# A change to a kernel

A Trainium2 kernel in raw Bass. Each change is traced through the code before it is run; then its result is given, and at the end why.

## The inputs

From the reference program:

~~~python
kernel_name = 'mk_macaron_d1_jaxref_r4_01ad4f'
~~~

The reference program's inputs, by name, type and shape:

~~~text
L0_attn_hidden_states: float32 [2, 2048, 256]
L0_attn_Wq: float32 [512, 256]
L0_attn_bq: float32 [512]
L0_attn_Wk: float32 [512, 256]
L0_attn_bk: float32 [512]
L0_attn_Wv: float32 [512, 256]
L0_attn_bv: float32 [512]
L0_attn_Wo: float32 [256, 512]
L0_attn_bo: float32 [256]
L0_ffn_w_gate: float32 [704, 256]
L0_ffn_w_up: float32 [704, 256]
L0_ffn_w_down: float32 [256, 704]
~~~

## The kernel

This version passes the check below. Parts that the changes do not touch are left out, as marked.

~~~python
from contextlib import ExitStack
import numpy as np
import concourse.bass as bass
from concourse import mybir
F32 = mybir.dt.float32
F32R = mybir.dt.float32r
ALU = mybir.AluOpType
ACT = mybir.ActivationFunctionType
AX_X = mybir.AxisListType.X
P = 128
BLOCK = 16
SIX = 6.0
# ... lines 13 to 16 left out
def between(c, first, last):
    return first <= c <= last if isinstance(c, int) else True
def macaron_kernel(nc, x_in, wq, bq, wk, bk, wv, bv, wo, bo, w_gate, w_up, w_down, out):
    T, D = x_in.shape
    I = w_gate.shape[0]
    E = wq.shape[0]
    B = 2
    S = T // B
    NT = T // P
    NS = S // P
    KD = D // P
    KE = E // P
    G = 2 * I
    GT = G // P
    Z = I + D
    ZB = Z // BLOCK
    HB = I // BLOCK
    HK = I // P
    HR = I - HK * P
    NG = S // 512
    QT = 4
# ... lines 38 to 43 left out
    SCORES_ALONE = {HQ - 1: (7,), NQ - 1: (5, 9, 13)}
    PR = 4
    VW = 2 * D + 2
# ... lines 47 to 53 stand in the diff
    ctx = ExitStack()
    with ctx:
        def sb(name, shape, dt=F32, at=ctx):
            return at.enter_context(nc.sbuf_tensor(name, shape, dt))
        def ps(name, shape):
            return ctx.enter_context(nc.psum_tensor(name, shape, F32))
        def sem(name):
            return ctx.enter_context(nc.semaphore(name))
# ... lines 62 to 65 left out
        wd_hl = sb("wd_hl", [P, HK + 1, 2 * D], F32R)
# ... lines 67 to 85 left out
        c_up = sb("c_up", [P, ZB])
        c_neg = sb("c_neg", [P, ZB])
        ffn = ExitStack()
        z = sb("z", [P, Z], at=ffn)
        y = sb("y", [P, Z], at=ffn)
        yabs_sb = sb("yabs_sb", [P, Z], at=ffn)
        rounded = sb("rounded", [P, Z], at=ffn)
        grid = sb("grid", [P, Z], at=ffn)
        zq = sb("zq", [P, Z + HR], at=ffn)
        amax = sb("amax", [P, ZB], at=ffn)
        s_up = sb("s_up", [P, ZB], at=ffn)
        s_inv = sb("s_inv", [P, ZB], at=ffn)
        s_neg = sb("s_neg", [P, 2, ZB], at=ffn)
        T_hi = sb("T_hi", [P, 2, HK + 1 + KD, P], F32R, at=ffn)
        T_lo = sb("T_lo", [P, 2, HK + KD, P], F32R, at=ffn)
        silu = sb("silu", [P, I], at=ffn)
# ... lines 102 to 111 left out
        wraw = sb("wraw", [P, NW * I], at=ffn)
        wy = sb("wy", [P, 2, I], at=ffn)
        wrnd = sb("wrnd", [P, I], at=ffn)
        wgrid = sb("wgrid", [P, 2, I], at=ffn)
        wst = sb("wst", [P, KD, P], at=ffn)
        wsm = sb("wsm", [P, 4, NW * HB], at=ffn)
# ... lines 118 to 145 left out
        bank2 = ps("bank2", [P, 2, 512])
# ... lines 147 to 150 left out
        out_banks = (bank5[:, 3, :], bank5[:, 4, :], bank2[:, 0, :], bank_b[:])
# ... lines 152 to 154 left out
        yabs = flat5[:, 3 * 512:3 * 512 + Z]
        dn = bank_b[:, 0:D]
        dn_last = bank4[:, 1, 0:D]
        wabs = (flat5[:, 3 * 512:3 * 512 + I], bank2[:].rearrange("p a n -> p (a n)")[:, 0:I])
        m_bank = bank4[:, 2, :]
        woT_bank = (bank_b[:], bank2[:, 0, :])
# ... lines 161 to 163 left out
        bq_sum = bank2[:, 0, 0:1 + KD]
        bq_row = xjunk[0:1].rearrange("p a d -> p (a d)")[:, 0:D + 1]
        ident_set, ident_done, half_set, neg_set = (sem("ident_set"), sem("ident_done"), sem("half_set"),
                                                    sem("neg_set"))
        gate_in, mixed_in, up_in, wd_in = sem("gate_in"), sem("mixed_in"), sem("up_in"), sem("wd_in")
        qk_in, wv_in, wo_in, b_in = sem("qk_in"), sem("wv_in"), sem("wo_in"), sem("b_in")
        x_parts = ((0, 4), (4, 8), (8, 16), (16, 24), (24, 32))
        x_in_s = [sem(f"x_in{n}") for n in range(len(x_parts))]
        wc = {k: sem("w_" + k) for k in ("amax", "up", "neg", "inv", "y", "y_pool", "abs", "rnd", "grid", "q", "T", "hi",
                                         "sub", "lo")}
        aw = {k: sem("aw_" + k) for k in ("bcast", "bk", "row", "row_s", "woT", "woT_s", "m", "m_hi", "m_sub", "m_lo", "nv", "nv_hi",
                                          "nv_sub", "nv_lo", "bq", "bq_s", "rows", "rows_s", "bias")}
        x_tot, x_nm, x_var, x_eps = sem("x_tot"), sem("x_nm"), sem("x_var"), sem("x_eps")
        stat_set, mv_done, g_stats, g_rstd, g_nmr = (sem("stat_set"), sem("mv_done"), sem("g_stats"),
                                                     sem("g_rstd"), sem("g_nmr"))
        total_done, nmean_done, stats_done = sem("total_done"), sem("nmean_done"), sem("stats_done")
        var_eps, rstd_done, nmr_done = sem("var_eps"), sem("rstd_done"), sem("nmr_done")
        gu_done, silu_done, gu_read, xn_done = sem("gu_done"), sem("silu_done"), sem("gu_read"), sem("xn_done")
        gate_done = sem("gate_done")
        amax_done, up_done, inv_done = sem("amax_done"), sem("up_done"), sem("inv_done")
# ... lines 184 to 190 stand in the diff
                                                          sem("khi_done"), sem("klo_done"))
        r_done, r_std, rb_done = sem("r_done"), sem("r_std"), sem("rb_done")
        v_done, vhi_done, vlo_done, ones_set = sem("v_done"), sem("vhi_done"), sem("vlo_done"), sem("ones_set")
        q_done, qhi_done, qlo_done, xb_done = sem("q_done"), sem("qhi_done"), sem("qlo_done"), sem("xb_done")
        s_done, evac_done, top_done, topT_done, m_done = (sem("s_done"), sem("evac_done"), sem("top_done"),
                                                          sem("topT_done"), sem("m_done"))
        mr_done, pv_first = sem("mr_done"), sem("pv_first")
        sh_done, spread_done, diff_done, exp_done = (sem("sh_done"), sem("spread_done"), sem("diff_done"),
                                                    sem("exp_done"))
        phi_done, plo_done, pv_done, ri_done, x_att = (sem("phi_done"), sem("plo_done"), sem("pv_done"),
                                                       sem("ri_done"), sem("x_att"))
        stored = sem("stored")
        sixths = sem("sixths")
        block = ctx.enter_context(nc.Block())
        def blocks(ap):
            return ap.rearrange("p (b k) -> p b k", k=BLOCK)
        def spread(ap, n):
            return ap.unsqueeze(2).to_broadcast([P, n, BLOCK])
        def ffn_rounds(step, first):
            for c in range(first, NT + 2):
                step(c, c % 2)
        def hidden(k):
            return between(k, 0, NT - 1)
        def ahead(k):
            return between(k, -LEAD, NT - LEAD - 1)
        def chain(k):
# ... lines 217 to 230 stand in the diff
        def T_bank(k):
            return bank5[:, 0:2, :] if k == NT - 2 else bank2[:]
        def early(k):
            return isinstance(k, int) and k < 0
        def yabs_of(f, k, lo, hi):
            return yabs_sb[:, lo:hi] if early(k) or f and (at(k, 0) or at(k, 1)) else yabs[:, lo:hi]
        def keys_bank(b, g):
            if b:
                return bank5[:, 0:2, :]
            return (bank5[:, 3:5, :], bank2[:], bank5[:, 2:4, :], bank2[:])[g]
        def query_bank(n, e):
            if e == 0:
                return bank5[:, 0, :]
            return bank2[:, 1, :] if n else bank5[:, 1, :]
        def top_bank(n):
            return bank2[:, 1, :] if n == HQ - 1 else bank5[:, 1, :]
# ... lines 247 to 260 left out
        def at(c, value):
            return isinstance(c, int) and c == value
        def part(c):
            return 0 if hidden(c) else I, Z if ahead(c) else I
        def weight_groups():
            for j in range(0, GT, 4):
                tiles = range(j, min(j + 4, GT))
                cols = slice(j * P, (tiles[-1] + 1) * P)
                for kd in range(KD):
                    yield ([wraw[:, t * D + kd * P:t * D + (kd + 1) * P] for t in tiles],
                           w1_hi[:, kd, cols], w1_lo[:, kd, cols], -(-(tiles[-1] + 1) * D // I))
            for k in range(0, HK + 1, 2):
                yield ([wraw[:, GT * D + dh * I + q * P:GT * D + dh * I + (q + 1) * P] if q < HK else wst[:, dh, :]
# ... lines 274 to 278 left out
        G1 = sum(n_pieces < NW for *_, n_pieces in groups)
        def group_bank(n, hi_dst):
            if n < G1:
                return (bank4[:, 0, :], bank4[:, 1, :], bank_b[:])[n % 3][:, 0:hi_dst.shape[1]]
            return (bank_b[:], bank2[:, 0, :])[(n - G1) % 2].rearrange("p (a d) -> p a d", d=D)
# ... lines 284 to 286 left out
        def _(sp):
            rows = x_in.rearrange("(t p) d -> p t d", p=P)
            def load_x(n):
                t = slice(*x_parts[n])
# ... lines 291 to 295 left out
            sp.dma_start(wraw[0:HR, 5 * D:6 * D], w_gate[5 * P:I, :]).then_inc(mixed_in, 16)
            sp.dma_start(wraw[HR:P, 5 * D:6 * D], w_up[0:P - HR, :]).then_inc(mixed_in, 16)
            sp.dma_start(wraw[:, 6 * D:GT * D].rearrange("p (j d) -> p j d", d=D),
                         w_up[P - HR:I, :].rearrange("(j p) d -> p j d", p=P)).then_inc(up_in, 16)
# ... lines 300 to 307 left out
            sp.dma_start(wraw[:, GT * D:].rearrange("p (j n) -> p j n", n=I),
# ... lines 309 to 323 left out
        def _(pool):
# ... lines 325 to 330 left out
            def inverse_std(n):
                t = slice(QT * n, QT * (n + 1))
# ... lines 333 to 342 left out
            def group_std(g):
                q = slice(4 * g, 4 * g + 4)
# ... lines 345 to 356 left out
            def output_std(g):
                q = slice(4 * g, 4 * g + 4)
# ... lines 359 to 367 left out
            def weight_q(i):
                c = slice(i * I, (i + 1) * I)
                pool.wait_ge(wc["neg"], SCALED[i])
                pool.wait_ge(wc["grid"], i + 1)
                last = nc.gpsimd.tensor_tensor(out=blocks(wraw[:, c]), in0=blocks(wgrid[:, i % 2, :]),
                                               in1=spread(wsm[:, 2, i * HB:(i + 1) * HB], HB), op=ALU.mult)
                if i >= 4:
                    for half in range(2):
                        last = nc.gpsimd.tensor_tensor(
                            out=blocks(wst[:, i - 4, half * HR:(half + 1) * HR]),
                            in0=blocks(wgrid[:, i % 2, HK * P:I]),
                            in1=spread(wsm[:, 2, i * HB + HK * P // BLOCK:(i + 1) * HB], HR // BLOCK), op=ALU.mult)
                last.then_inc(wc["q"], 1)
            def weight_y(i):
# ... lines 382 to 385 left out
                nc.gpsimd.tensor_tensor(out=blocks(wy[:, i % 2, :]), in0=blocks(wraw[:, i * I:(i + 1) * I]),
                                        in1=spread(wsm[:, 3, i * HB:(i + 1) * HB], HB),
# ... lines 388 to 400 left out
            def ffn_step(f):
                def residual(t, par):
# ... lines 403 to 413 stand in the diff
                    if f or between(k, 1 - LEAD, NT - 1):
                        pool.wait_ge(T_done, number(f, k) - 1)
                    pieces = []
                    if ahead(k):
                        pieces += [(I, Z, Z + HR - D)]
                    if hidden(k):
                        pieces += [(0, I, 0), (I - HR, I, I)]
                    for lo, hi, to in pieces:
                        nb = (hi - lo) // BLOCK
                        last = nc.gpsimd.tensor_tensor(out=blocks(zq[:, to:to + hi - lo]), in0=blocks(grid[:, lo:hi]),
                                                       in1=spread(s_neg[:, par, lo // BLOCK:hi // BLOCK], nb),
                                                       op=ALU.mult)
                    last.then_inc(zq_done, 1)
                def step(c, par):
# ... lines 428 to 434 stand in the diff
                        group_std(c // 4 + 2)
                    if f == 0 and c % 4 == 1 and 5 <= c < NT:
                        output_std((c - 5) // 4)
                    if f == 0 and c == NT:
                        output_bias()
                return step
            first_ffn, second_ffn = ffn_step(0), ffn_step(1)
# ... lines 442 to 458 left out
            pool.wait_ge(y_done, 1)
# ... lines 460 to 463 left out
            def p_lower(n, c):
                pool.wait_ge(phi_done, CH * n + c + 1)
                nc.gpsimd.tensor_tensor(out=lower_buf(n, c), in0=score_buf(n, c), in1=upper_buf(n, c).bitcast(F32),
                                        op=ALU.subtract).then_inc(plo_done, 1)
# ... lines 468 to 505 left out
            second_ffn(-5, 1)
# ... lines 507 to 523 left out
            for c in range(-1, 3):
                second_ffn(c, c % 2)
            inverse_std(NQ - 3)
            for c in range(3, 8):
                second_ffn(c, c % 2)
            inverse_std(NQ - 2)
            for c in range(8, 12):
                second_ffn(c, c % 2)
            inverse_std(NQ - 1)
            ffn_rounds(second_ffn, 12)
        @block.vector
        def _(dve):
# ... lines 536 to 539 left out
            def group_statistics(g):
                tiles = range(4 * g, 4 * g + 4)
                q = slice(tiles[0], tiles[-1] + 1)
# ... lines 543 to 553 left out
            def weight_scales(n, first, last):
                c = slice(first * HB, last * HB)
                nc.vector.tensor_reduce(out=wsm[:, 0, c], in_=blocks(wraw[:, first * I:last * I]), axis=AX_X,
# ... lines 557 to 565 left out
            def weight_y(i):
# ... lines 567 to 569 left out
                nc.vector.tensor_tensor(out=blocks(wy[:, i % 2, :]), in0=blocks(wraw[:, i * I:(i + 1) * I]),
                                        in1=spread(wsm[:, 3, i * HB:(i + 1) * HB], HB),
                                        op=ALU.mult).then_inc(wc["y"], 1)
            def weight_grid(i):
# ... lines 574 to 584 left out
                nc.vector.scalar_tensor_tensor(out=wgrid[:, i % 2, :], in0=wabs_i, scalar=ROUND, in1=wrnd[:],
                                               op0=ALU.max, op1=ALU.subtract).then_inc(wc["grid"], 1)
# ... lines 587 to 592 left out
            def row_terms_whole(b):
                t = slice(b * NS, (b + 1) * NS)
# ... lines 595 to 598 left out
                nc.vector.tensor_scalar(out=r_all[:, t], in0=r_all[:, t], scalar1=r0[:], scalar2=None,
                                        op0=ALU.add).then_inc(rb_done, 1)
            def ffn_step(f):
# ... lines 602 to 607 stand in the diff
                    lo, hi = part(k)
                    n = slice(lo // BLOCK, hi // BLOCK)
                    if hi == Z:
                        dve.wait_ge(xn_done, NT * f + k + LEAD + 1)
                    if lo == 0:
                        dve.wait_ge(gu_read, NT * f + k + 1)
                    nc.vector.tensor_reduce(out=amax[:, n], in_=blocks(z[:, lo:hi]), axis=AX_X, op=ALU.max,
                                            apply_absolute_value=True).then_inc(amax_done, 1)
                    dve.wait_ge(amax_done, number(f, k))
                    nc.vector.scalar_tensor_tensor(out=s_up[:, n], in0=amax[:, n], scalar=TINY * SIX,
                                                   in1=c_up[:, n], op0=ALU.max, op1=ALU.mult).then_inc(up_done, 1)
                    if f or between(k, 2 - LEAD, NT - 1):
                        dve.wait_ge(zq_done, number(f, k) - 2)
                    nc.vector.scalar_tensor_tensor(out=s_neg[:, par, n], in0=amax[:, n], scalar=TINY * SIX,
                                                   in1=c_neg[:, n], op0=ALU.max, op1=ALU.mult)
                    dve.wait_ge(up_done, number(f, k))
                    if between(k, 1, NT - 1) and ahead(k - 1):
                        dve.wait_ge(yx_done, NT * f + k + LEAD)
                    nc.vector.reciprocal(s_inv[:, n], s_up[:, n]).then_inc(inv_done, 1)
                def to_grid(k):
# ... lines 628 to 637 stand in the diff
                                                   op1=ALU.add).then_inc(rnd_done, 1)
                    dve.wait_ge(rnd_done, number(f, k))
                    if f or between(k, 1 - LEAD, NT - 1):
                        dve.wait_ge(zq_done, number(f, k) - 1)
                    nc.vector.scalar_tensor_tensor(out=grid[:, lo:hi], in0=abs_k, scalar=ROUND,
                                                   in1=rounded[:, lo:hi], op0=ALU.max,
                                                   op1=ALU.subtract).then_inc(grid_done, 1)
                def scaled(k):
                    lo, hi = part(k)
                    dve.wait_ge(inv_done, number(f, k))
                    if lo == I:
                        nc.vector.tensor_tensor(out=blocks(y[:, I:Z]), in0=blocks(z[:, I:Z]),
                                                in1=spread(s_inv[:, HB:ZB], D // BLOCK),
                                                op=ALU.mult).then_inc(yx_done, 1)
                    else:
# ... lines 653 to 659 stand in the diff
                        scaled(NT - 1)
                        to_grid(NT - 2)
                        quantised_late(NT - 2, 1 - par)
                        return
                    if c < -3 and chain(c + 1):
                        to_grid(c + 1)
                    if chain(c + 2):
                        scales(c + 2, par)
                    if f == 0 and c == -2:
                        scaled(c + 2)
                        to_grid(c + 1)
# ... lines 671 to 680 stand in the diff
                        tile_statistics(4 * g)
                        tile_statistics(4 * g + 1)
                    if c % 4 == 3 and g < NT // 4:
# ... lines 684 to 695 stand in the diff
                    nc.vector.tensor_tensor(out=T_lo[:, par, 0:4, :], in0=bank[:, 0:4, :],
                                            in1=T_hi[:, par, 0:4, :].bitcast(F32),
                                            op=ALU.subtract).then_inc(late_lo, 1)
                    dve.wait_ge(hi_done, number(f, k))
                    nc.vector.tensor_tensor(out=T_lo[:, par, 4:HK, :], in0=bank[:, 4:HK, :],
                                            in1=T_hi[:, par, 4:HK, :].bitcast(F32), op=ALU.subtract)
                    nc.vector.tensor_tensor(out=T_hi[HR:P, par, HK + KD, :], in0=bank[HR:P, HK + KD, :],
                                            in1=T_hi[HR:P, par, HK + KD, :].bitcast(F32),
                                            op=ALU.subtract).then_inc(late_lo, 1)
                def quantised_late(k, par):
                    dve.wait_ge(grid_done, number(f, k))
                    dve.wait_ge(T_done, number(f, k - 1))
                    nc.vector.tensor_tensor(out=blocks(zq[:, 0:I]), in0=blocks(grid[:, 0:I]),
                                            in1=spread(s_neg[:, par, 0:HB], HB), op=ALU.mult)
                    nc.vector.tensor_tensor(out=blocks(zq[:, I:I + HR]), in0=blocks(grid[:, I - HR:I]),
                                            in1=spread(s_neg[:, par, HB - HR // BLOCK:HB], HR // BLOCK),
                                            op=ALU.mult).then_inc(zq_done, 1)
                def residual_last():
# ... lines 714 to 716 left out
                def step(c, par):
                    blocks_of(c, par)
                    if f == 0 and c >= 0:
                        input_statistics(c)
                    if hidden(c + 3):
                        product(c + 3)
# ... lines 723 to 725 left out
                        quantised_late(NT - 1, 1 - par)
                        lower_late(c, par)
                    if c == NT - 1:
# ... lines 729 to 737 stand in the diff
            weight_scales(2, 1, 2)
            dve.wait_ge(up_in, 16)
            weight_scales(3, 2, 4)
# ... lines 741 to 756 left out
            def keys_lower(b, g):
                dve.wait_ge(khi_done, b * NG + (g + 1))
                cols = slice(g * 512, (g + 1) * 512)
                nc.vector.tensor_tensor(out=k_lo[:, :, cols], in0=keys_bank(b, g), in1=k_hi[:, :, cols].bitcast(F32),
                                        op=ALU.subtract).then_inc(klo_done, 1)
            def queries_lower(n, e):
                dve.wait_ge(qhi_done, KD * n + e + 1)
                nc.vector.scalar_tensor_tensor(out=q_lo[:, e, :], in0=query_bank(n, e), scalar=bqk[:, e:e + 1],
                                               in1=q_hi[:, e, :].bitcast(F32), op0=ALU.add,
                                               op1=ALU.subtract).then_inc(qlo_done, 1)
            def values_lower(b, h):
                dve.wait_ge(vhi_done, VH * b + h + 1)
                t = slice(2 * h, 2 * h + 2)
                nc.vector.tensor_tensor(out=v_hl[:, t, D + 2:], in0=value_bank(h), in1=v_hl[:, t, 0:D].bitcast(F32),
                                        op=ALU.subtract).then_inc(vlo_done, 1)
# ... lines 772 to 786 left out
            def shift_of(n):
# ... lines 788 to 793 left out
                nc.vector.tensor_tensor(out=shift[:], in0=mr[:], in1=r, op=ALU.subtract).then_inc(sh_done, 1)
            def shifted(n, c):
# ... lines 796 to 798 left out
                nc.vector.tensor_tensor(out=p, in0=p, in1=shift_bank, op=ALU.subtract).then_inc(diff_done, 1)
# ... lines 800 to 937 left out
            scales(-4, 0)
            shifted(n, 0)
            scaled(-4)
            shifted(n, 1)
            to_grid(-4)
# ... lines 943 to 945 left out
            scales(-3, 1)
            scaled(-3)
            for c in range(4, 7):
                shifted(n, c)
            to_grid(-3)
            shifted(n, 7)
            shifted(n, 8)
            scales(-2, 0)
            scaled(-2)
            for c in range(9, CH):
                shifted(n, c)
            to_grid(-2)
            scales(-1, 1)
            scaled(-1)
            second_product(0)
            to_grid(-1)
            scales(0, 0)
            scaled(0)
            second_product(1)
            scales(1, 1)
            to_grid(0)
            scaled(1)
            second_product(2)
            to_grid(1)
# ... lines 970 to 976 stand in the diff
        @block.scalar
        def _(act):
# ... lines 979 to 982 left out
            def upper_group(n):
                _, hi_dst, lo_dst, _ = groups[n]
                act.wait_ge(wc["T"], n + 1)
                nc.scalar.activation(hi_dst, group_bank(n, hi_dst), ACT.Copy).then_inc(wc["hi"], 1)
            def lower_group(n):
                _, hi_dst, lo_dst, _ = groups[n]
                act.wait_ge(wc["sub"], n + 1)
                nc.scalar.activation(lo_dst, group_bank(n, hi_dst), ACT.Copy).then_inc(wc["lo"], 1)
# ... lines 991 to 1004 left out
            def minus_means(g):
                q = slice(4 * g, 4 * g + 4)
# ... lines 1007 to 1082 left out
                act.wait_ge(x_att, t + 1 if t < NT - QT else NT)
                statistics(t, NT + t)
            def ffn_step(f):
# ... lines 1086 to 1098 stand in the diff
                        act.wait_ge(x_att, NT)
                    if f == 0 and at(k, 0):
                        act.wait_ge(aw["row_s"], 1)
                    nc.scalar.activation(yabs_of(f, k, lo, hi), y[:, lo:hi], ACT.Abs, scale=ROUND).then_inc(abs_done, 1)
# ... lines 1103 to 1107 left out
                def bank_of(k):
                    return T_bank(k).rearrange("p a (n t) -> p (a n) t", t=P)
                def chain_upper(k, par):
                    bank = bank_of(k)
                    t = slice(0, HK + 1 + KD) if hidden(k) else slice(HK, HK + KD)
                    act.wait_ge(T_done, number(f, k))
                    nc.scalar.activation(T_hi[:, par, t, :], bank[:, t, :], ACT.Copy).then_inc(hi_done, 1)
                def late_upper(k, par):
                    bank = bank_of(k)
                    act.wait_ge(T_done, number(f, k))
                    nc.scalar.activation(T_hi[:, par, 0:4, :], bank[:, 0:4, :], ACT.Copy).then_inc(late_hi, 1)
# ... lines 1119 to 1126 stand in the diff
                    last.then_inc(lo_done, 1)
                def silu_gate(t):
                    act.wait_ge(gate_done, NT * f + t + 1)
                    if f or between(t, 1, NT - 1):
                        act.wait_ge(gu_read, NT * f + t)
                    nc.scalar.activation(silu[:], gu[:, 0:I], ACT.Silu).then_inc(silu_done, 1)
                def normalise(t):
# ... lines 1134 to 1137 left out
                    if f or between(t, 1, NT - 1):
                        act.wait_ge(yx_done, NT * f + t)
                    nc.scalar.activation(z[:, I:Z], x[:, t, :], ACT.Identity, scale=rstd[:, bass.ds(t, 1)],
                                         bias=nmr[:, bass.ds(t, 1)]).then_inc(xn_done, 1)
                def step(c, par):
                    measured = f == 0 and 0 <= c - 2 < NT - 2
                    extra = f == 0
                    if chain(c + 1) and (f or not last(c + 1)) and (f or c != -1):
# ... lines 1146 to 1150 left out
                    if late(c) and chain(c):
# ... lines 1152 to 1154 left out
                    if hidden(c - 1) and c < NT and c != NT - 2:
# ... lines 1156 to 1163 left out
                    if chain(c) and not late(c):
# ... lines 1165 to 1169 left out
                    if measured:
                        minus_mean(c - 2, c - 2)
                    if c >= 0 and hidden(c + 3):
# ... lines 1173 to 1179 stand in the diff
                    if extra and c == -2:
                        nv_upper()
                        normalise(5)
# ... lines 1183 to 1201 left out
                return step, normalise, absolute, chain_upper, chain_rest, silu_gate
            step, normalise, absolute, chain_upper, chain_rest, silu_gate = ffn_step(0)
# ... lines 1204 to 1246 left out
            ffn_rounds(step, -2)
            step2, normalise, absolute, chain_upper, chain_rest, silu_gate = ffn_step(1)
# ... lines 1249 to 1411 left out
        def _(pe):
# ... lines 1413 to 1418 left out
            def product(dst, left, right, first=True):
# ... lines 1420 to 1442 left out
            def query_bias():
                pe.wait_ge(aw["row_s"], 1)
                one = ident[0:1, 0:1]
                cols = [bq_row[:, D:D + 1].to_broadcast([1, P])] + [bq_row[:, e * P:(e + 1) * P] for e in range(KD)]
                for n, col in enumerate(cols):
# ... lines 1448 to 1457 left out
            def value_output_product(dt):
# ... lines 1459 to 1461 left out
                product(nv_bank[:, dt * D:(dt + 1) * D], wv_s[:, :, dt * P:(dt + 1) * P], woT,
# ... lines 1463 to 1467 left out
            def key_bias_row():
                pe.wait_ge(aw["bcast"], 1)
                product(rk_sum, bkB, wq_s).then_inc(aw["rows"], 1)
            def value_bias_row():
                product(bv_sum, bvB, woT, False).then_inc(aw["rows"], 1)
            def weight_lower(n):
                _, hi_dst, _, _ = groups[n]
                pe.wait_ge(wc["hi"], n + 1)
                nc.tensor.matmul(group_bank(n, hi_dst), lhsT=neg_ident[:], rhs=hi_dst, start=False, stop=True,
                                 skip_group_check=True).then_inc(wc["sub"], 1)
            def keep_running(n):
                for _ in range(n):
                    nc.tensor.matmul(bank5[:, 3, :], lhsT=neg_ident[:], rhs=groups[0][1], start=True, stop=True)
            def transpose_group(n):
                srcs, hi_dst, _, pieces = groups[n]
                pe.wait_ge(wc["q"], pieces)
                if n < G1:
                    if n >= 3:
                        pe.wait_ge(wc["lo"], n - 2)
# ... lines 1487 to 1490 left out
                elif n == G1 + 2:
                    pe.wait_ge(wc["lo"], n - 1)
# ... lines 1493 to 1499 left out
            def gate_up(par, part):
                lo, hi = ((0, 512), (512, 1024), (1024, G))[part]
                terms = [(T, kd, w) for kd in range(KD)
                         for T, w in ((T_hi, w1_hi), (T_hi, w1_lo), (T_lo, w1_hi))]
                for n, (T, kd, w) in enumerate(terms):
                    last = nc.tensor.matmul(gu[:, lo:hi], lhsT=T[:, par, HK + kd, :], rhs=w[:, kd, lo:hi],
# ... lines 1506 to 1510 left out
            def project_down_first(par, dn):
                terms = [(k, half) for k in range(HK) for half in (0, D)]
                for n, (k, half) in enumerate(terms):
                    nc.tensor.matmul(dn, lhsT=T_hi[:, par, k, :], rhs=wd_hl[:, k, half:half + D],
                                     start=n == 0, stop=False)
            def project_down_rest(par, dn):
                terms = [(T_hi, HK + KD, HK, half) for half in (0, D)] + [(T_lo, k, k, 0) for k in range(HK)]
                for n, (T, k, wk, half) in enumerate(terms):
                    last = nc.tensor.matmul(dn, lhsT=T[:, par, k, :], rhs=wd_hl[:, wk, half:half + D],
                                            start=False, stop=n == len(terms) - 1)
# ... lines 1521 to 1530 stand in the diff
                last.then_inc(T_done, 1)
# ... lines 1532 to 1538 stand in the diff
                else:
                    last = nc.tensor.matmul(bank2[:, 1, P:3 * P], lhsT=neg_ident[:],
# ... lines 1541 to 1553 stand in the diff
                        pe.wait_ge(gu_read, NT * f + c + 3)
                        gate_up(1 - par, 0)
                    if gated and c < 0:
                        gate_up(1 - par, 1)
                        gate_up(1 - par, 2)
# ... lines 1559 to 1566 stand in the diff
                        pe.wait_ge(aw["woT_s"], 2)
                        value_output_product(0)
                    transpose_chain(f, c)
# ... lines 1570 to 1574 left out
                        weight_lower(G1 + 2)
                    if gated and c >= 0:
                        gate_up(1 - par, 1)
# ... lines 1578 to 1584 stand in the diff
                        weight_lower(G1 + 1)
                    if gated and c >= 0:
                        gate_up(1 - par, 2)
                    if hidden(c):
                        if f and c == 0:
                            pe.wait_ge(x_att, NT)
                        if f or c:
# ... lines 1592 to 1601 stand in the diff
                    transpose_chain(f, NT - 2)
                    if f == 0:
                        transpose_keys(0, 0)
# ... lines 1605 to 1609 left out
                def down_late(par, dn):
                    pe.wait_ge(late_hi, 2 * f + par + 1)
                    if par == 0:
                        pe.wait_ge(down_done, (NT - 1) * f + NT - 2)
                    for k in range(HK):
                        if k == 4:
                            pe.wait_ge(hi_done, number(f, NT - 2 + par))
                        for half in (0, D):
                            nc.tensor.matmul(dn, lhsT=T_hi[:, par, k, :], rhs=wd_hl[:, k, half:half + D],
                                             start=k == 0 and half == 0, stop=False)
                def down_late_rest(par, dn):
                    terms = [(T_lo, k, k, 0) for k in range(HK)] + [(T_hi, HK + KD, HK, half) for half in (0, D)]
                    for n, (T, k, wk, half) in enumerate(terms):
                        if n in (0, 4):
                            pe.wait_ge(late_lo, 4 * f + 2 * par + 1 + n // 4)
# ... lines 1625 to 1627 left out
                return step, last_two
            def transpose_keys(b, g):
# ... lines 1630 to 1634 left out
                for kd in range(KD):
                    for a in range(4):
                        last = transpose(to[:, kd, a * P:(a + 1) * P], keys_input(b, g, a)[:, kd * P:(kd + 1) * P])
                last.then_inc(kT_done, 1)
            def rounds(f, first):
                step, last_two = ffn_step(f)
                for c in range(first, NT - 2):
                    step(c, c % 2)
# ... lines 1643 to 1662 left out
            query_row(1)
            weight_lower(5)
            chain_lower(0, -4, 0)
# ... lines 1666 to 1672 stand in the diff
            transpose_chain(0, -3)
            pe.wait_ge(aw["m_lo"], 1)
            gate_up(0, 2)
            chain_lower(0, -3, 1)
# ... lines 1677 to 1679 left out
            def queries(n):
# ... lines 1681 to 1686 left out
                cols = slice(g * QT * P, (g + 1) * QT * P)
                terms = [(m, kk, kd) for kd in range(KD)
                         for m, kk in ((m_hi, k_hi), (m_hi, k_lo), (m_lo, k_hi))]
                for e in range(KD):
                    if n == 0 and e == 1:
                        pe.wait_ge(x_last, 1)
                    for i, (m, kk, kd) in enumerate(terms):
                        last = nc.tensor.matmul(query_bank(n, e), lhsT=m[:, kd, e * P:(e + 1) * P],
                                                rhs=kk[:, kd, cols], start=i == 0, stop=i == len(terms) - 1)
                    last.then_inc(q_done, 1)
            def values(b, h):
# ... lines 1698 to 1704 left out
                for a in range(2):
                    t = slice((2 * h + a) * P, (2 * h + a + 1) * P)
                    terms = [(kk, kd, half) for kd in range(KD)
                             for kk, half in ((k_hi, 0), (k_hi, D), (k_lo, 0))]
                    for i, (kk, kd, half) in enumerate(terms):
                        last = nc.tensor.matmul(value_bank(h)[:, a, :], lhsT=kk[:, kd, t],
                                                rhs=nv[:, kd, half:half + D], start=i == 0 and a == 0,
                                                stop=i == len(terms) - 1, skip_group_check=True)
                last.then_inc(v_done, 1)
            def scores(n, c):
# ... lines 1715 to 1722 left out
                t = slice(c * P, (c + 1) * P)
                terms = [(kk, q, kd) for kd in range(KD)
                         for kk, q in ((k_hi, q_hi), (k_hi, q_lo), (k_lo, q_hi))]
                for i, (kk, q, kd) in enumerate(terms):
                    last = nc.tensor.matmul(score_bank(c), lhsT=kk[:, kd, t], rhs=q[:, kd, :],
# ... lines 1728 to 1744 left out
            def weighted_values(n, c):
# ... lines 1746 to 1752 left out
                for a in LAST_ORDER if ends else range(QT):
# ... lines 1754 to 1757 left out
                    hi, lo = upper_buf(n, c), lower_buf(n, c)
# ... lines 1759 to 1851 left out
            transpose_chain(1, -4)
            weighted_values(n, 0)
            weighted_values(n, 1)
# ... lines 1855 to 1861 stand in the diff
            weighted_values(n, 5)
            transpose_chain(1, -3)
            weighted_values(n, 6)
            chain_lower(1, -3, 1)
            weighted_values(n, 7)
# ... lines 1867 to 1873 stand in the diff
            pe.wait_ge(gu_read, NT + 1)
# ... lines 1875 to 1881 stand in the diff
            pe.wait_ge(gu_read, NT + 2)
            for columns in range(3):
                gate_up(0, columns)
# ... lines 1885 to 1904 left out
~~~

## The check

Each version is built for the chip and then run in the instruction-level simulator with its race detector on. The run must end, and the outputs must be finite and agree with the reference within bounds. A version can fail by a data race, a semaphore race, a deadlock, NaN or inf, wrong values, a read of memory that it has not written, or a refusal by the build. The simulator fills memory that was never written with NaN and refuses most reads of bytes that still belong to an earlier tile. The race detector takes semaphore waits and drains, with what follows from them, as order. Queue order serves between TensorE's matmuls and transposes, except in the row-tile case below; on another engine it does not order a compute instruction's write after an earlier compute instruction's read, whatever the distance. It also counts as data races, when nothing orders them, two engines on one PSUM bank and 32-partition quadrant, reads included; two matmuls from different row tiles of one tiling mode into one bank and quadrant; and two Pool instructions in which different Q7 cores both read or both write the same 16 partitions, the cores being counted from each operand's start partition. A wait on an engine's compute instruction covers its earlier compute instructions. Most reads of SBUF or PSUM bytes last written under another tensor's name are refused, padding included.

## Change 1, to the kernel above

~~~diff
--- before.py
+++ after.py
@@ -47,7 +47,6 @@
     ROOT = float(np.sqrt(D))
     SCALE = 1.0 / float(np.sqrt(D))
     LEAD = 4
-    FREE_FROM = NT - 2 * 5
     NCH = NT + LEAD
     NW = 6
     assert HR == 64 and G == GT * P and GT * D == 4 * I and E == 4 * P and NS == 16
@@ -184,7 +183,7 @@
         y_done, yx_done, abs_done = sem("y_done"), sem("yx_done"), sem("abs_done")
         rnd_done, grid_done, zq_done = sem("rnd_done"), sem("grid_done"), sem("zq_done")
         T_done, hi_done, sub_done, lo_done = sem("T_done"), sem("hi_done"), sem("sub_done"), sem("lo_done")
-        first_lo, late_hi, late_lo = sem("first_lo"), sem("late_hi"), sem("late_lo")
+        vector_lo, late_hi, late_lo = sem("vector_lo"), sem("late_hi"), sem("late_lo")
         dn_done, down_done, x_new, x_last = sem("dn_done"), sem("down_done"), sem("x_new"), sem("x_last")
         o_eps, o_rstd, o_nmr = sem("o_eps"), sem("o_rstd"), sem("o_nmr")
         xk_done, xk2_done, kT_done, khi_done, klo_done = (sem("xk_done"), sem("xk2_done"), sem("kT_done"),
@@ -217,14 +216,27 @@
             return between(k, -LEAD, NT - 1)
         def number(f, k):
             return NCH * f + k + LEAD + 1
-        def number_lo(f, k):
-            return (NCH - 2) * f + k + LEAD + 1
+        def by_product(f, k):
+            return chain(k) and not late(k) and not by_vector(f, k)
+        def product_lowers(f, k):
+            whole = sum(by_product(0, j) for j in range(-LEAD, NT)) if f else 0
+            return whole + sum(by_product(f, j) for j in range(-LEAD, k + 1))
+        def whole(f, k):
+            return (3 if f else 2) <= k <= NT - LEAD - 1
+        def scaled_apart(f, k):
+            before = sum(not whole(0, j) for j in range(NT)) if f else 0
+            return before + sum(not whole(f, j) for j in range(k + 1))
+        def wait_scaled(engine, f, k):
+            if hidden(k) and not whole(f, k):
+                engine.wait_ge(y_done, scaled_apart(f, k))
+            if ahead(k):
+                engine.wait_ge(yx_done, NT * f + k + LEAD + 1)
         def last(k):
             return isinstance(k, int) and k == NT - 1
         def late(k):
             return k >= NT - 2
         def by_vector(f, k):
-            return isinstance(k, int) and 0 <= k < NT - 3 and (f == 1 or k >= FREE_FROM or k >= 4 and k % 4 < 2)
+            return isinstance(k, int) and (0 if f else 4) <= k < NT - 3
         def vector_lowers(f, k):
             whole = sum(by_vector(0, j) for j in range(NT)) if f else 0
             return whole + sum(by_vector(f, j) for j in range(k + 1))
@@ -403,11 +415,12 @@
                     pool.wait_ge(down_done, (NT - 1) * f + t + 1)
                     nc.gpsimd.tensor_tensor(out=x[:, t, :], in0=x[:, t, :], in1=down[:, par, :],
                                             op=ALU.add).then_inc(x_new, 1)
-                def scaled_x(k):
+                def scaled_by_pool(k):
+                    lo = 0 if whole(f, k) else I
                     pool.wait_ge(inv_done, number(f, k))
                     pool.wait_ge(rnd_done, number(f, k) - 1)
-                    nc.gpsimd.tensor_tensor(out=blocks(y[:, I:Z]), in0=blocks(z[:, I:Z]),
-                                            in1=spread(s_inv[:, HB:ZB], D // BLOCK),
+                    nc.gpsimd.tensor_tensor(out=blocks(y[:, lo:Z]), in0=blocks(z[:, lo:Z]),
+                                            in1=spread(s_inv[:, lo // BLOCK:ZB], (Z - lo) // BLOCK),
                                             op=ALU.mult).then_inc(yx_done, 1)
                 def quantised(k, par):
                     pool.wait_ge(grid_done, number(f, k))
@@ -428,7 +441,7 @@
                     if hidden(c - 1) and c < NT:
                         residual(c - 1, 1 - par)
                     if hidden(c + 2) and ahead(c + 2):
-                        scaled_x(c + 2)
+                        scaled_by_pool(c + 2)
                     if chain(c + 1) and not late(c + 1):
                         quantised(c + 1, 1 - par)
                     if f == 0 and c >= 0 and c % 4 == 0 and c // 4 + 2 < NT // 4:
@@ -602,6 +615,8 @@
                 def product(t):
                     dve.wait_ge(silu_done, NT * f + t + 1)
                     dve.wait_ge(gu_done, NT * f + t + 1)
+                    if t and whole(f, t - 1):
+                        wait_scaled(dve, f, t - 1)
                     nc.vector.tensor_tensor(out=z[:, 0:I], in0=gu[:, I:G], in1=silu[:],
                                             op=ALU.mult).then_inc(gu_read, 1)
                 def scales(k, par):
@@ -628,10 +643,7 @@
                     lo, hi = part(k)
                     y_k = z if last(k) else y
                     abs_k = silu[:] if last(k) else yabs_of(f, k, lo, hi)
-                    if lo == 0:
-                        dve.wait_ge(y_done, NT * f + k + 1)
-                    if hi == Z:
-                        dve.wait_ge(yx_done, NT * f + k + LEAD + 1)
+                    wait_scaled(dve, f, k)
                     dve.wait_ge(abs_done, number(f, k))
                     nc.vector.scalar_tensor_tensor(out=rounded[:, lo:hi], in0=abs_k, scalar=ROUND,
                                                    in1=y_k[:, lo:hi], op0=ALU.max,
@@ -653,7 +665,7 @@
                         nc.vector.tensor_tensor(out=blocks((z if last(k) else y)[:, 0:I]), in0=blocks(z[:, 0:I]),
                                                 in1=spread(s_inv[:, 0:HB], HB),
                                                 op=ALU.mult).then_inc(y_done, 1)
-                        dve.wait_ge(y_done, NT * f + k + 1)
+                        dve.wait_ge(y_done, scaled_apart(f, k))
                 def blocks_of(c, par):
                     if c == NT - 3:
                         scales(NT - 1, par)
@@ -671,10 +683,10 @@
                         return
                     if c >= -3 and chain(c + 1):
                         to_grid(c + 1)
-                    if chain(c + 2):
+                    if chain(c + 2) and not whole(f, c + 2):
                         scaled(c + 2)
                     if by_vector(f, c):
-                        lower_first(c, par)
+                        lower(c, par)
                 def input_statistics(c):
                     g = (c + 10) // 4
                     if c % 4 == 2 and g < NT // 4:
@@ -684,12 +696,15 @@
                         tile_statistics(4 * g + 2)
                         tile_statistics(4 * g + 3)
                         group_statistics(g)
-                def lower_first(k, par):
+                def lower(k, par):
+                    bank = T_bank(k).rearrange("p a (n t) -> p (a n) t", t=P)
                     dve.wait_ge(hi_done, number(f, k))
-                    nc.vector.tensor_tensor(out=T_lo[:, par, 0:4, :],
-                                            in0=bank2[:, 0, :].rearrange("p (n t) -> p n t", t=P),
-                                            in1=T_hi[:, par, 0:4, :].bitcast(F32),
-                                            op=ALU.subtract).then_inc(first_lo, 1)
+                    n = slice(0, HK + KD if ahead(k) else HK)
+                    nc.vector.tensor_tensor(out=T_lo[:, par, n, :], in0=bank[:, n, :],
+                                            in1=T_hi[:, par, n, :].bitcast(F32), op=ALU.subtract)
+                    nc.vector.tensor_tensor(out=T_hi[HR:P, par, HK + KD, :], in0=bank[HR:P, HK + KD, :],
+                                            in1=T_hi[HR:P, par, HK + KD, :].bitcast(F32),
+                                            op=ALU.subtract).then_inc(vector_lo, 1)
                 def lower_late(k, par):
                     bank = T_bank(k).rearrange("p a (n t) -> p (a n) t", t=P)
                     dve.wait_ge(late_hi, 2 * f + k - NT + 3)
@@ -729,9 +744,9 @@
                         lower_late(c, par)
                         if f:
                             residual_last()
-                return step, blocks_of, product, residual_last, scales, to_grid, scaled, lower_first
+                return step, blocks_of, product, residual_last, scales, to_grid, scaled, lower
             first_ffn, first_blocks, first_product, first_residual_last, *_ = ffn_step(0)
-            second_ffn, _, second_product, _, scales, to_grid, scaled, second_lower_first = ffn_step(1)
+            second_ffn, _, second_product, _, scales, to_grid, scaled, second_lower = ffn_step(1)
             dve.wait_ge(gate_in, 16)
             weight_scales(1, 0, 1)
             dve.wait_ge(mixed_in, 16 * 3)
@@ -970,7 +985,7 @@
             finish_last(0)
             scales(2, 0)
             finish_last(1, 2, 3)
-            second_lower_first(0, 0)
+            second_lower(0, 0)
             scaled(2)
             second_product(3)
             ffn_rounds(second_ffn, 1)
@@ -1086,13 +1101,10 @@
                 def absolute(k):
                     lo, hi = part(k)
                     if last(k):
-                        act.wait_ge(y_done, NT * f + k + 1)
+                        act.wait_ge(y_done, scaled_apart(f, k))
                         nc.scalar.activation(silu[:], z[:, lo:hi], ACT.Abs, scale=ROUND).then_inc(abs_done, 1)
                         return
-                    if lo == 0:
-                        act.wait_ge(y_done, NT * f + k + 1)
-                    if hi == Z:
-                        act.wait_ge(yx_done, NT * f + k + LEAD + 1)
+                    wait_scaled(act, f, k)
                     if f or between(k, 1 - LEAD, NT - 1):
                         act.wait_ge(grid_done, number(f, k) - 1)
                     if f and at(k, 2):
@@ -1119,8 +1131,8 @@
                     nc.scalar.activation(T_hi[:, par, 4:8:3, :], bank[:, 4:8:3, :], ACT.Copy).then_inc(hi_done, 1)
                 def chain_rest(k, par):
                     bank = bank_of(k)
-                    t = slice(4 if by_vector(f, k) else 0, HK + KD) if hidden(k) else slice(HK, HK + KD)
-                    act.wait_ge(sub_done, number_lo(f, k))
+                    t = slice(0, HK + KD) if hidden(k) else slice(HK, HK + KD)
+                    act.wait_ge(sub_done, product_lowers(f, k))
                     last = nc.scalar.activation(T_lo[:, par, t, :], bank[:, t, :], ACT.Copy)
                     if hidden(k):
                         last = nc.scalar.activation(T_hi[HR:P, par, HK + KD, :], bank[HR:P, HK + KD, :], ACT.Copy)
@@ -1173,7 +1185,7 @@
                         silu_gate(c + 3)
                     if extra and c == -2:
                         query_row()
-                    if chain(c) and not late(c):
+                    if by_product(f, c):
                         chain_rest(c, par)
                     if extra and c == NT - 3:
                         absolute(NT - 1)
@@ -1521,10 +1533,10 @@
                 last.then_inc(dn_done, 1)
             def transpose_chain(f, c):
                 pe.wait_ge(zq_done, number(f, c))
-                x_cols = [(HK + kd, Z + HR - D + kd * P) for kd in range(KD)]
+                x_cols = [(HK + kd, Z + HR - D + kd * P) for kd in range(KD)] if ahead(c) else []
                 cols = x_cols
                 if hidden(c):
-                    cols = [(n, n * P) for n in range(HK)] + ([] if late(c) else x_cols) + [(HK + KD, HK * P)]
+                    cols = [(n, n * P) for n in range(HK)] + x_cols + [(HK + KD, HK * P)]
                 for m, (n, col) in enumerate(cols):
                     last = transpose_to(T_bank(c)[:, n // 4, (n % 4) * P:(n % 4 + 1) * P],
                                         zq[:, col:col + P], m == 0 or n == 4)
@@ -1532,7 +1544,7 @@
             def chain_lower(f, c, par):
                 pe.wait_ge(hi_done, number(f, c))
                 if hidden(c):
-                    for bank in range(1 if by_vector(f, c) else 0, 2):
+                    for bank in range(2):
                         last = nc.tensor.matmul(bank2[:, bank, :], lhsT=neg_ident[:],
                                                 rhs=T_hi[:, par, 4 * bank:4 * bank + 4, :],
                                                 start=False, stop=True, skip_group_check=True)
@@ -1541,13 +1553,18 @@
                                             rhs=T_hi[:, par, HK:HK + KD, :],
                                             start=False, stop=True, skip_group_check=True)
                 last.then_inc(sub_done, 1)
+            def wait_lowered(f, k):
+                if by_vector(f, k):
+                    pe.wait_ge(vector_lo, vector_lowers(f, k))
+                else:
+                    pe.wait_ge(lo_done, product_lowers(f, k))
             def ffn_step(f):
                 def step(c, par):
                     gated = c + 3 < NT
                     extra = f == 0
                     if extra and c == -1:
                         query_bias()
-                    pe.wait_ge(lo_done, number_lo(f, c) - 1)
+                    wait_lowered(f, c - 1)
                     if extra and c == -1:
                         value_output_lower()
                     if gated:
@@ -1559,8 +1576,6 @@
                     if extra and c == 0:
                         transpose_group(G1 + 2)
                         pe.wait_ge(wc["lo"], G1 + 2)
-                    if by_vector(f, c - 1):
-                        pe.wait_ge(first_lo, vector_lowers(f, c - 1))
                     if f and c == 0:
                         pe.wait_ge(x_att, NT - QT + 1)
                     if extra and c == -2:
@@ -1578,7 +1593,8 @@
                     if extra and c == NT - 3:
                         pe.wait_ge(gu_read, NT)
                         key_bias_row()
-                    chain_lower(f, c, par)
+                    if by_product(f, c):
+                        chain_lower(f, c, par)
                     if extra and c == -1:
                         transpose_group(G1 + 1)
                         weight_lower(G1)
@@ -1592,10 +1608,9 @@
                             pe.wait_ge(down_done, (NT - 1) * f + c)
                         else:
                             pe.wait_ge(wc["lo"], len(groups))
+                        pe.wait_ge(hi_done, number(f, c))
                         project_down_first(par, dn)
-                        pe.wait_ge(lo_done, number_lo(f, c))
-                        if by_vector(f, c):
-                            pe.wait_ge(first_lo, vector_lowers(f, c))
+                        wait_lowered(f, c)
                         project_down_rest(par, dn)
                 def last_two():
                     pe.wait_ge(gu_read, NT * (f + 1))
@@ -1666,7 +1681,7 @@
             query_row(2)
             query_row(3)
             pe.wait_ge(wc["lo"], G1)
-            pe.wait_ge(lo_done, number_lo(0, -4))
+            wait_lowered(0, -4)
             gate_up(0, 0)
             key_query_lower()
             gate_up(0, 1)
@@ -1855,7 +1870,7 @@
             chain_lower(1, -4, 0)
             weighted_values(n, 2)
             weighted_values(n, 3)
-            pe.wait_ge(lo_done, number_lo(1, -4))
+            wait_lowered(1, -4)
             gate_up(0, 0)
             gate_up(0, 1)
             weighted_values(n, 4)
@@ -1867,7 +1882,7 @@
             pe.wait_ge(diff_done, CH * NQ)
             gate_up(0, 2)
             weighted_values(n, 8)
-            pe.wait_ge(lo_done, number_lo(1, -3))
+            wait_lowered(1, -3)
             transpose_chain(1, -2)
             weighted_values(n, 9)
             chain_lower(1, -2, 0)
@@ -1875,7 +1890,7 @@
             for columns in range(3):
                 gate_up(1, columns)
             weighted_values(n, 10)
-            pe.wait_ge(lo_done, number_lo(1, -2))
+            wait_lowered(1, -2)
             transpose_chain(1, -1)
             weighted_values(n, 11)
             chain_lower(1, -1, 1)
~~~

### Trace

1. Hunks in order.
- `FREE_FROM` goes; `first_lo` becomes `vector_lo`.
- New helpers: `by_product`, `product_lowers`, `whole`, `scaled_apart`, `wait_scaled`. `by_vector` becomes 4..NT-4 for f=0 and 0..NT-4 for f=1.
- Pool `scaled_by_pool` writes `y[:, 0:Z]` for whole k, else `y[:, I:Z]`, and increments `yx_done`.
- DVE `product` gains a wait. `to_grid`, `scaled` and ACT `absolute` use the new counts. `scaled` is skipped for whole k.
- `lower` now lowers from both banks of `bank2`: slots 0:HK+KD (0:HK when not `ahead`) into `T_lo`, and rows HR:P of slot HK+KD in place in `T_hi`.
- ACT `chain_rest` and PE `chain_lower` run only for `by_product`.
- `transpose_chain` drops x columns when not `ahead`.
- PE gets `wait_lowered` and a `hi_done` wait before `project_down_first`.

2. Sizes. `x_parts` ends at 32, so NT=32. `GT*D == 4*I` with GT=2I/128 gives D=256, KD=2. The loads use 5 full tiles plus HR=64, so HK=5, I=704, Z=960. T slots are 0-4 hidden, 5-6 x and 7 mixed: 8 slots, two banks. Whole k is 2..27 (f=0) and 3..27 (f=1). The vector lowers 4..28 and 0..28.

3. Does `y_done` match `scaled_apart`? For f=0, DVE runs `scaled` for k=0, 1, 28, 29, 30, 31, hence six increments, and `scaled_apart(0,31)`=6. For f=1, k=0, 1, 2 are explicit calls and 28..31 follow, seven more. `scaled(2)` is still called explicitly, and `whole(1,2)` is false. Counts agree. `yx_done`: four by DVE (k<0), then 28 by Pool, 32 per f, matching `NT * f + k + LEAD + 1`. Only the width of Pool's write changed, not the number of increments.

4. Can Pool's wide write of y race with readers of the previous y? Pool waits `rnd_done, number(f, k) - 1`. That increment is `to_grid(k-1)`, which itself waited `abs_done` and `wait_scaled`. For k=2, f=0 it therefore covers DVE's own y write of k=1, ACT's Abs and DVE's read. At the other edge, `scaled(28)` on DVE follows `to_grid(27)`, which waited `yx_done` and then `rnd_done`. Both edges are ordered.

5. z and s_inv are now read by Pool in the hidden columns. `product(t)` overwrites z[:, 0:I]; `if t and whole(f, t - 1)` waits `yx_done` for t-1. For t=28 that is k=27, count 32; for t=29, `scaled(28)` ended on its own `y_done` wait. The amax read of z is covered by `amax_done`. `reciprocal` into `s_inv` for k waits `yx_done, NT * f + k + LEAD`, exactly k-1's count, whenever k is at least 1 and k-1 is ahead, which includes every whole k. Ordered as well.

6. Does the new wait in `product` close a cycle? DVE step c: `scales(c+2)`, `to_grid(c+1)`, `lower(c)`, `product(c+3)`, the last waiting on Pool's `scaled_by_pool(c+2)` in Pool step c. Pool step c first does `residual(c-1)`, needing down of c-1, which PE projects in step c-1 after `lower(c-1)` on DVE. Pool then needs `inv_done(c+2)` and `rnd_done(c+1)`, both earlier on DVE. Nothing there needs `product(c+3)`, whose first PE user is step c+1's `gate_up`. `lower(c)` needs `hi_done(c)`: ACT's `chain_upper(c)`, after PE's transposes in step c, which need Pool's `quantised(c)` of step c-1. No cycle appears. The `inverse_std` calls between Pool steps are partly left out; PE step c+1 already needed Pool step c's `quantised(c+1)`, so the new edge asks for nothing beyond that.

7. `sub_done` and `lo_done` counts. f=0 by_product: -4..3 and 29, nine; f=1: -4..-1 and 29, five. For f=0 PE calls `chain_lower` explicitly for -4 and -3, then within steps for -2..3 and 29; for f=1 explicitly for -4..-1, then within steps for 29. `product_lowers(0,29)`=9 and `product_lowers(1,-4)`=10. `chain_rest` waits the same number and increments `lo_done` once. `vector_lo`: 25 for f=0; f=1 starts at 26 with `second_lower(0, 0)`, then `ffn_rounds(second_ffn, 1)` gives 1..28. Each is consistent.

8. Does `lower` touch anything unprotected? `hi_done(f,k)` means ACT has read both banks and written T_hi. `T_lo[:, par]` was last read by PE for k-2: `project_down_rest` in step k-2 and `gate_up(1 - par, ...)` in step k-1, all before T_done(k), hence before hi_done(k). ACT's next write of that T_hi parity waits T_done(k+2), behind `wait_lowered(f, k)` on PE. The in-place slot 7 rows 64..127 are read by PE only after `wait_lowered(f, c)`, and the increment is on the second instruction, which covers the first. Operands are one PSUM and one SBUF input, legal on the Vector engine.

9. PSUM collisions on bank2 while DVE reads it. The Trainium skill's PSUM page makes same bank and quadrant access by two engines an error, reads included. After the transposes of step c, PE next writes bank2 in step c+1, past `wait_lowered(f, c)`. Setup uses of bank2 (`weight_lower(G1 + 1)`, `woT_bank`, `bq_sum`) come at c ≤ 0, where k is by_product in f=0. ACT no longer reads bank2 after `chain_upper` for vector tiles. Printed lines show no overlap.

10. `project_down_first` previously relied on `chain_lower`'s `hi_done` wait. For vector tiles that is gone, but `pe.wait_ge(hi_done, number(f, c))` stands just before it. `gate_up(1 - par, ...)` follows `wait_lowered(f, c - 1)`, covering T_hi and T_lo of c-1.

11. Dropped x columns at k=28 and 29: `chain_upper` still copies slots 0:8, so slots 5 and 6 are read without a new write. Is that an unwritten read? Those bytes hold tile 27's transposes, written under `bank2`. The PSUM page says a starting matmul clears bits, not data, so the read is finite. For k=29 `chain_lower` with `start=False` overwrites slots 5-6, their bits being clear, with finite values; `chain_rest` copies them. No consumer exists: `gate_up` at c=28 uses chain 27, and c=29 is not gated. `lower(28)` takes only slots 0:5 and 7. Harmless.

12. Left-out lines may still name `number_lo`, `first_lo` or `y_done` with an old count; the printed ones do not, apart from `pool.wait_ge(y_done, 1)`, satisfied by `scaled(0)`.

13. Weighing: all counts, WAR edges and PSUM turns close. The riskiest new access is Pool's read of `z[:, 0:I]` against DVE's `product`, closed by `wait_scaled(dve, f, t - 1)`; next is the stale slot read in step 11. The forecast is that the version passes.

Verdict before the run: it passes the check (chance of passing: 83 in 100).

### Result

The version passed the check. It also gave the right result on a Trainium2 chip.

## Why change 1 passed

A near version failed with a data race:

~~~text
RaceCondition: Single-core race (core 0)
WRITE(T_hi) without proper synchronization with prior op READ(T_hi) which is PE instruction #351, but this WRITE is only synchronized with PE instructions through #337.
Prior Instruction I-7284 :  PE Matmult out=[dt.float32@bank_b_set:[[512, 128], [1, 256]]] in=[dt.float32r@wd_hl_set+256:[[3072, 128], [1, 256]], dt.float32r@T_hi_set:[[2048, 128], [1, 128]]] start_tensor_calc=False stop_tensor_calc=False tile_size=(128, 128) tile_position=(0, 0) 
[cut]
~~~

From that version to this one:

~~~diff
--- before.py
+++ after.py
@@ -1609,4 +1609,5 @@
                         else:
                             pe.wait_ge(wc["lo"], len(groups))
+                        pe.wait_ge(hi_done, number(f, c))
                         project_down_first(par, dn)
                         wait_lowered(f, c)
~~~

It could most easily have broken at `project_down_first`, which reads `T_hi[:, par, k, :]`. Before the change every non-late tile ran `chain_lower(f, c, par)`, whose first line waits `hi_done`. The change runs it only under `by_product(f, c)`, so for vector tiles that wait leaves PE. `pe.wait_ge(hi_done, number(f, c))` before `project_down_first(par, dn)` restores it.

The near version lacks only that line. Its message names a PE read of `T_hi_set` at parity 0, slot 0, against `wd_hl_set+256` into `bank_b_set`: `project_down_first` at k=0, second half. The write is likely ACT's `chain_upper` for the same tile, since the cut message does not name it. It is ordered with PE only through #337, likely the last transpose, which increments `T_done`. Two `gate_up` parts of 6 matmuls and the k=0 first half then make 351 for the named matmul, which fits. So PE could read `T_hi` before ACT refilled it.

The deciding rule comes from the code and the message: the read needs a wait that covers ACT's refill of `T_hi`, here the one on `hi_done`, because `T_done` orders ACT after the transposes, not after the projection. The Trainium skill's overview says engines run in parallel and synchronize only through semaphores.

The trace in hindsight. Step 10 decided it: it saw that `chain_lower` had carried the `hi_done` wait and quoted the line that replaces it, though step 13 ranked Pool's read of `z[:, 0:I]` as riskier. Recounted: 9 and 5 product lowers, 25 and 29 vector lowers, 6 and 7 separate scalings, and 32 `yx_done` per pass all agree. Steps 6, 7, 9 and 12 rested partly on left-out lines; the simulator pass settles their doubts for the check, including leftover old names and the stale slots of step 11. The chip run gave the right result.

To carry over. When a change makes a call conditional, list the semaphore waits inside that call and check that each later reader on the same engine, here the down projection reading `T_hi`, is still covered by a wait on the skipped path.
